# A change to a kernel

A Trainium2 kernel in raw Bass. Each change is traced through the code before it is run; then its result is given, and at the end why.

## The inputs

From the reference program:

~~~python
kernel_name = 'mk_adaln_d1_jaxref_r8_2f0ffc'
~~~

The reference program's inputs, by name, type and shape:

~~~text
L0_attn_x: float32 [4, 1024, 128]
L0_attn_Wq: float32 [128, 128]
L0_attn_Wk: float32 [32, 128]
L0_attn_Wv: float32 [32, 128]
L0_attn_Wo: float32 [128, 128]
L0_attn_q_norm_w: float32 [8]
L0_attn_k_norm_w: float32 [8]
L0_ffn_W1: float32 [8, 128, 512]
L0_ffn_b1: float32 [8, 512]
L0_ffn_W2: float32 [8, 512, 128]
L0_ffn_b2: float32 [8, 128]
L0_c: float32 [4, 128]
L0_wmod: float32 [128, 768]
~~~

## The kernel

This version passes the check below. Parts that the changes do not touch are left out, as marked.

~~~python
from contextlib import ExitStack
import numpy as np
import concourse.bass as bass
from concourse import mybir
ALU = mybir.AluOpType
ACT = mybir.ActivationFunctionType
F32 = mybir.dt.float32
BF16 = mybir.dt.bfloat16
I32 = mybir.dt.int32
AX = mybir.AxisListType
P = 128
NB, SEQ, D = 4, 1024, 128
NH, NKV, HD = 16, 4, 8
REP = NH // NKV
NQK = NH + NKV
NE, DFF = 8, 512
NC = DFF // P
QB = 512
TU = QB // P
TB = SEQ // P
NPIECE = 3
KR = NPIECE * NPIECE * HD
CAP = 30.0
SCALE = float(HD) ** -0.5
LN_EPS, RMS_EPS = 1e-5, 1e-6
QKVW = (NH + 2 * NKV) * HD
VW = 32
RING = 4
KB_OF = (TU, 2 * TU)
SLOTS_OF = (NKV * KB_OF[0], NKV * KB_OF[1])
SLOTS = sum(SLOTS_OF)
assert SLOTS % RING == 0 and SLOTS_OF[0] % RING == 0
SETUP_USES = 1 + NB
PREP = ["stat", "root", "xn", "lnT", "qkv0", "qkv1", "square", "rms", "rroot", "heads", "spin_q", "spin_k",
        "qT", "qT2", "kT", "kT2"]
WITH_BANK = {"lnT", "qkv0", "qkv1", "qT", "kT", "turn", "oT", "wo", "rank", "hsT", "ffn", "w8", "b2"}
STEPS = (2 * QB + NE * (P - 1)) // P
QUARTERS = -(-STEPS // TU)
WROW = 2 * DFF + NC
WRING = 4
LEAD = 2
NOW = 7
def prep_items(half):
    return [(what, half, None) for what in PREP]
CHAIN = ["oT", "wo", "stat2", "root2", "xn2", "pick", "pick2", "rank", "place", "steps"]
def quarter_steps(q):
    return min(TU, STEPS - TU * q)
def experts(steps, following):
    out = []
    ahead = steps + following
    for j, (u, back) in enumerate(steps):
        items = []
        if u == 0 and j == 0:
            items.append(("hsT", 0, back))
        if u == STEPS - 1 and j + 1 < len(steps):
            items.append(("hsT", 0, steps[j + 1][1]))
        if (u + 1) % TU == 0 and u + 1 < STEPS:
            items.append(("hsT", (u + 1) // TU, back))
        items.append(("ffn", u, back))
        if j + LEAD < len(ahead):
            items.append(("weights", *ahead[j + LEAD]))
        if u == STEPS - 1:
            items.append(("end", 0, back))
        out.append(items)
    return out
EARLY = [(u, 2) for u in range(NOW, STEPS)]
LATE = [(u, 2) for u in range(STEPS)] + [(u, 1) for u in range(NOW)]
FIRST = [(u, 1) for u in range(NOW)]
TAIL = [(u, 2) for u in range(NOW, STEPS)] + [(u, 1) for u in range(STEPS)]
def shift(steps):
    return [(u, back - 1) for u, back in steps[:LEAD]]
def plan(kind, qb, prep=None):
    nkb, n = KB_OF[qb], SLOTS_OF[qb]
    at = [[] for _ in range(n)]
    def put(slot, *items):
        at[min(slot, n - 1)] += items
    for k in range(NKV - 1):
        put((k + 1) * nkb + 1, ("turn", k, 0))
    if prep:
        half, start, count = prep
        for i, item in enumerate(prep_items(half)):
            put(start + i * count // len(PREP), item)
        put(start + count + 2, ("v", half, None))
    if (kind, qb) == ("first", 0):
        return at
    put(1, ("turn", NKV - 1, 1))
    if qb and kind != "first":
        put(1, ("w8", 0, 3))
        put(2, ("b2", 0, 3))
    for what, slot in zip(CHAIN, (2, 3, 3, 4, 4, 5, 5, 6, 6, 6)):
        put(slot, (what, 0, 1))
    for t in range(TU):
        put(7 + t // 2, ("scatter", t, 1))
    put(9, ("sorted", 0, 1))
    if kind == "first":
        steps, first, last = FIRST, 18, n
        put(10, ("weights", 0, 1), ("weights", 1, 1))
        following = shift(EARLY)
    elif qb == 0:
        steps, first, last = EARLY, 0, 13
        following = shift(LATE)
    else:
        steps, first, last = LATE, 0, n
        following = shift(EARLY)
    for j, items in enumerate(experts(steps, following)):
        slot = first + j * (last - first) // len(steps)
        for item in items:
            if item[0] == "end":
                put(slot + 1, item)
                for t in range(TU):
                    put(slot + 2 + t // 2, ("gather", t, item[2]))
                if qb:
                    put(slot + 6, ("w8", 0, item[2]), ("b2", 0, item[2]))
            elif item[0] == "hsT" and at[slot] and at[slot][-1][0] == "end":
                put(slot, item)
            else:
                put(slot, item)
    return at
PLAN = {
    ("first", 0): plan("first", 0, (1, 0, 11)),
    ("first", 1): plan("first", 1, (0, 7, 22)),
    ("mid", 0): plan("mid", 0, (1, 0, 11)),
    ("mid", 1): plan("mid", 1, (0, 7, 22)),
    ("last", 0): plan("last", 0, (1, 0, 11)),
    ("last", 1): plan("last", 1),
}
def tail():
    steps = experts(TAIL, [])
    held, own = steps[:STEPS - NOW], steps[STEPS - NOW:]
    out = [("turn", NKV - 1, 1)] + held[0]
    chain = [(what, 0, 1) for what in CHAIN]
    out += chain[:2] + held[1] + chain[2:5] + held[2] + chain[5:7] + held[3] + chain[7:]
    for t in range(TU):
        out += [("scatter", t, 1)] + held[4 + t - 4 * (t > 3)] * (t < 3)
    out.append(("sorted", 0, 1))
    out += held[7]
    for j, items in enumerate(own):
        out += items
        if 2 <= j < 2 + TU:
            out.append(("gather", j - 2, 2))
        if j == 9:
            out += [("w8", 0, 2), ("b2", 0, 2)]
    out += [("w8", 0, 1)] + [("gather", t, 1) for t in range(TU)] + [("b2", 0, 1)]
    return out
PLAN_TAIL = tail()
for steps_first, steps_next in ((("first", 1), EARLY), (("mid", 1), EARLY), (("last", 1), TAIL)):
    banked = [i for slot in PLAN[steps_first] for i in slot if i[0] in WITH_BANK]
    assert banked[-1] == ("ffn", NOW - 1, 1) and steps_next[0][0] == NOW
def uses(items):
    return sum(i[0] in WITH_BANK for i in items)
def uses_of(p):
    return sum(uses(s) for s in p)
USES_SETUP = SETUP_USES + uses(prep_items(0))
USES = {kind: uses_of(PLAN[kind, 0]) + uses_of(PLAN[kind, 1]) for kind in ("first", "mid", "last")}
assert USES["mid"] % 2 == 0
def use_base(kind, qb, i):
    if kind == "setup":
        return 0
    base = USES_SETUP + (uses_of(PLAN[kind, 0]) if qb == 1 else 0)
    if kind == "mid":
        base += USES["first"] + i * USES["mid"]
    if kind in ("last", "tail"):
        base += USES["first"] + (NB - 2) * USES["mid"] + (USES["last"] if kind == "tail" else 0)
    return base
def slot_base(b, qb):
    return b * SLOTS + qb * SLOTS_OF[0]
def slot_shape(qb, l):
    kv, kb = divmod(l, KB_OF[qb])
    d = kb - TU * qb
    return kv, kb, max(d, 0) * P, d >= 0
def diagonals(qb, l):
    return sum(slot_shape(qb, i)[3] for i in range(l))
def unit_of(b, qb, back):
    half = (qb - back) % 2
    return b - (back - qb + half) // 2, half, 2 * b + qb - back
def spread(ap, axis, n):
    shape = list(ap.shape)
    assert shape[axis] == 1
    shape[axis] = n
    return ap.broadcast_to(tuple(shape))
def wait(eng, sem, value):
    if isinstance(value, int) and value <= 0:
        return
    eng.wait_ge(sem, value)
CHAIN_LOOP = 178
def adaln_block(nc, x, wqkv, wo, q_w, k_w, weights, b2, c, wmod, rope, out, chain_counts):
    ctx = ExitStack()
    with ctx:
        def sb(name, shape, dt=F32):
            return ctx.enter_context(nc.sbuf_tensor(name, shape, dt))
        def ps(name, shape, dt=F32):
            return ctx.enter_context(nc.psum_tensor(name, shape, dt))
        def sem(name):
            return ctx.enter_context(nc.semaphore(name))
# ... lines 195 to 209 left out
        Q = [sb(f"q_stack{i}", [KR, NH, QB], BF16) for i in range(2)]
        K = [sb(f"k_stack{i}", [KR, i + 1, NKV, QB], BF16) for i in range(2)]
        V = [sb(f"v_pad{i}", [P, KB_OF[i], NKV, VW]) for i in range(2)]
# ... lines 213 to 246 left out
        w8 = sb("w8", [P, 2, TU, NE])
# ... lines 248 to 259 left out
        ends = sb("ends", [P, NE])
# ... lines 261 to 263 left out
        place = sb("place", [P, 2, 2, TU], I32)
# ... lines 265 to 276 left out
        q_dram = nc.dram_tensor("q_dram", (NB, 2, NPIECE, HD, NH, QB), BF16, kind="Internal").ap()
        k_dram = nc.dram_tensor("k_dram", (NB, 2, NPIECE, HD, NKV, QB), BF16, kind="Internal").ap()
        h_dram = [nc.dram_tensor(f"h_dram{i}", (STEPS * P, D), F32, kind="Internal").ap() for i in range(2)]
        y_dram = [nc.dram_tensor(f"y_dram{i}", (STEPS * P, D), F32, kind="Internal").ap() for i in range(2)]
# ... lines 281 to 291 left out
        s_chain = sem("s_chain")
# ... lines 293 to 307 left out
        s_place = sem("s_place")
# ... lines 309 to 318 left out
        s_gathered = sem("s_gathered")
        s_sum = sem("s_sum")
        s_out = sem("s_out")
        def ds(i, n):
            return slice(i, i + n) if isinstance(i, int) else bass.ds(i, n)
        STORES = 2 * NPIECE
        LOADS = (NPIECE + 1, NPIECE + 2)
        CONSTS = 14
        block = ctx.enter_context(nc.Block())
        @block.sync
        def _(sp):
# ... lines 330 to 338 left out
            sp.dma_start(x_all[:, TU:, :], xt[:, TU:, :]).then_inc(s_x, 16)
            sp.dma_start(b2_sb[:, :], b2).then_inc(s_b2, 16)
            sp.wait_ge(s_zero, 1)
            for i in range(2):
                sp.dma_start(h_dram[i].rearrange("(s p) d -> p s d", p=P), spread(y_sb[:, 0, 0:1, :], 1, STEPS)) \
                    .then_inc(s_h_zero, 16)
            def store_pieces(b, half):
                sp.wait_ge(s_split, 2 * (2 * b + half) + 2)
                sp.sem_inc(s_alone, 1)
                for i in range(NPIECE):
                    for dst, src in ((k_dram, k_pieces), (q_dram, q_pieces)):
                        dst = dst[ds(b, 1), half, i, :, :, :].rearrange("a d h t -> h (a d) t")
                        sp.dma_start(dst, src[:, i, :]).then_inc(s_stored, 16)
            def load_stacks(b, qb):
                sp.wait_ge(s_stored, 16 * STORES * (2 * b + qb + 1))
                sp.sem_inc(s_alone, 1)
                wait(sp, s_scored, 2 * (slot_base(b, 0) if qb else slot_base(b, 0) - SLOTS_OF[1]))
                sp.sem_inc(s_alone, 1)
                for half in range(qb + 1):
                    src = k_dram[ds(b, 1), half, :, :, :, :].rearrange("a j d h t -> a (j d) (h t)")
                    sp.dma_start(K[qb][:, half, :, :], spread(src, 0, NPIECE)).then_inc(s_stack[qb], 16)
                for i in range(NPIECE):
                    src = q_dram[ds(b, 1), qb, i, :, :, :].rearrange("a d h t -> a d (h t)")
                    rows = slice(i * NPIECE * HD, (i + 1) * NPIECE * HD)
                    sp.dma_start(Q[qb][rows, :, :], spread(src, 0, NPIECE)).then_inc(s_stack[qb], 16)
            xo = out.rearrange("b (t p) d -> p (b t) d", p=P)
            def store_out(b, qb):
                sp.wait_ge(s_sum, 2 * b + qb + 2)
                sp.sem_inc(s_alone, 1)
                here = ds(b * TB + qb * TU, TU)
                sp.dma_start(xo[:, here, :], x_all[:, here, :]).then_inc(s_out, 16)
            def load_sorted(qb, unit):
                sp.wait_ge(s_scattered, 16 * 2 * TU * (unit + 1))
                sp.sem_inc(s_alone, 1)
                wait(sp, s_turned, QUARTERS * unit)
                sp.sem_inc(s_alone, 1)
                sp.dma_start(h_sorted[:, :, :], h_dram[qb].rearrange("(s p) d -> p s d", p=P)).then_inc(s_sorted, 16)
            def store_y(qb, unit, q):
                sp.wait_ge(s_y_free, QUARTERS * unit + q + 1)
                sp.sem_inc(s_alone, 1)
                if q == 0:
                    wait(sp, s_sum, unit)
                    sp.sem_inc(s_alone, 1)
                n = quarter_steps(q)
                rows = y_dram[qb][q * TU * P:(q * TU + n) * P, :]
                sp.dma_start(rows.rearrange("(s p) d -> p s d", p=P), y_sb[:, q % 2, 0:n, :]).then_inc(s_y_stored[q % 2], 16)
            def do(item, b, qb):
                kind, which, back = item
                if kind == "kT2":
                    b = b if which else b + 1
                    store_pieces(b, which)
                    load_stacks(b, which)
                if back is None:
                    return
                ub, uqb, unit = unit_of(b, qb, back)
                if kind == "sorted":
                    load_sorted(uqb, unit)
                if kind == "ffn" and which and which % TU == 0:
                    store_y(uqb, unit, which // TU - 1)
                if kind == "end":
                    store_y(uqb, unit, QUARTERS - 1)
                if kind == "b2":
                    store_out(ub, uqb)
            def phase(b, qb, kind):
                for slot in PLAN[kind, qb]:
                    for item in slot:
                        do(item, b, qb)
            store_pieces(0, 0)
            load_stacks(0, 0)
            for qb in range(2):
                phase(0, qb, "first")
            with sp.Fori(0, NB - 2) as i:
                for qb in range(2):
                    phase(i + 1, qb, "mid")
            for qb in range(2):
                phase(NB - 1, qb, "last")
# ... lines 415 to 418 left out
        def _(pool):
            own = [0]
            def done(ins):
                own[0] += 1
                ins.then_inc(s_const, 1)
            done(nc.gpsimd.memset(ident[:, :], 0.0))
# ... lines 425 to 431 left out
            for v in V:
                done(nc.gpsimd.memset(v[:, :, :, :], 0.0))
            pool.wait_ge(s_const, own[0])
            done(nc.gpsimd.affine_select(out=ident[:, :], in_=ident[:, :], compare_op=ALU.not_equal, fill=1.0, base=0,
                                         pattern=[[-1, P]], channel_multiplier=1))
# ... lines 437 to 440 left out
            for v in V:
                done(nc.gpsimd.memset(v[:, :, :, HD:HD + 1], 1.0))
            pool.wait_ge(s_const, own[0])
            pool.wait_ge(s_rope_in, 48)
            for n in range(2):
                w = spread(qk_w[:, n:n + 1, :], 1, TB)
                nc.gpsimd.tensor_tensor(rope_w[:, 0, n, :, :], rope_sb[:, 0, :, :], w, ALU.mult).then_inc(s_tables, 1)
                for half in range(2):
                    here = slice(half * HD // 2, (half + 1) * HD // 2)
                    there = slice((1 - half) * HD // 2, (2 - half) * HD // 2)
                    nc.gpsimd.tensor_tensor(rope_w[:, 1, n, :, here], rope_sb[:, 1, :, here],
                                            w[:, :, there], ALU.mult).then_inc(s_tables, 1)
            def pad_values(b, qb):
                pool.wait_ge(s_roped, 2 * b + qb + 1)
                wait(pool, s_pv, slot_base(b, 0) if qb else slot_base(b, 0) - SLOTS_OF[1])
                pool.sem_inc(s_alone, 1)
                src = qkv[:, 0:KB_OF[qb], NQK * HD:].rearrange("p t (k d) -> p t k d", d=HD)
                nc.gpsimd.tensor_copy(V[qb][:, :, :, 0:HD], src).then_inc(s_v[qb], 1)
            def pool_wait(sem, value):
                wait(pool, sem, value)
                pool.sem_inc(s_alone, 1)
            def scatter(qb, unit, t):
                if t == 0:
                    pool_wait(s_xn2, unit + 1)
                    pool_wait(s_place, unit + 1)
                    pool_wait(s_sorted, 16 * unit)
                for j in range(2):
                    to = bass.IndirectOffsetOnAxis(place[:, qb, j, t:t + 1], 0)
                    nc.gpsimd.indirect_dma_start(h_dram[qb], to, xn2[:, t, :], None).then_inc(s_scattered, 16)
            def load_weights(qb, unit, u):
                pool_wait(s_w_row, unit + 1)
                had = u - WRING if u >= WRING else max(range(u, STEPS, WRING)) - STEPS
                pool_wait(s_h1_used, STEPS * unit + had + 1)
                row = bass.IndirectOffsetOnAxis(w_row[:, qb, u:u + 1], 0)
                nc.gpsimd.indirect_dma_start(w_ring[:, u % WRING, :], None, weights, row).then_inc(s_weights[u % WRING], 16)
            def gather(qb, unit, t):
                if t == 0:
                    for i in range(2):
                        pool_wait(s_y_stored[i], 16 * (QUARTERS // 2 * (unit + 1) + 1))
                    pool_wait(s_sum, unit + 1)
                for j in range(2):
                    at = bass.IndirectOffsetOnAxis(place[:, qb, j, t:t + 1], 0)
                    nc.gpsimd.indirect_dma_start(y_tok[:, j, t, :], None, y_dram[qb], at).then_inc(s_gathered, 16)
            def do(item, b, qb):
                kind, which, back = item
                if kind == "v":
                    pad_values(b if which else b + 1, which)
                if back is None:
                    return
                _, uqb, unit = unit_of(b, qb, back)
                if kind == "scatter":
                    scatter(uqb, unit, which)
                if kind == "weights":
                    load_weights(uqb, unit, which)
                if kind == "gather":
                    gather(uqb, unit, which)
            def phase(b, qb, items):
                for l in range(SLOTS_OF[qb]):
                    g = slot_base(b, qb) + l
                    kv, kb, off, diagonal = slot_shape(qb, l)
                    if diagonal:
                        pool.wait_ge(s_exp, g + 1)
                        pool.sem_inc(s_alone, 1)
                        tri = probs[:, l % RING, :, off:off + P]
                        nc.gpsimd.affine_select(out=tri, in_=tri, compare_op=ALU.is_ge, fill=0.0, base=0,
                                                pattern=[[0, REP], [1, P]], channel_multiplier=-1).then_inc(s_masked, 1)
                    for item in items[l]:
                        do(item, b, qb)
            pool.sem_inc(s_sorted, 16)
            pool.sem_inc(s_sum, 1)
            for i in range(2):
                pool.sem_inc(s_y_stored[i], 16)
            pad_values(0, 0)
            phase(0, 0, PLAN["first", 0])
            pool.wait_ge(s_h_zero, 32)
            phase(0, 1, PLAN["first", 1])
            with pool.Fori(0, NB - 2) as i:
                for qb in range(2):
                    phase(i + 1, qb, PLAN["mid", qb])
            for qb in range(2):
                phase(NB - 1, qb, PLAN["last", qb])
# ... lines 522 to 542 left out
            def exponential(b, qb, l):
                g = slot_base(b, qb) + l
                _, _, off, _ = slot_shape(qb, l)
                p = probs[:, l % RING, :, off:QB]
                act.wait_ge(s_tanh, 2 * g + 2)
                nc.scalar.activation(p, p, ACT.Exp, scale=CAP).then_inc(s_exp, 1)
            def phase(b, qb, last=False):
                n = SLOTS_OF[qb]
                for l in range(n):
                    if l + 1 < n:
                        cap(b, qb, l + 1)
                    elif not last:
                        cap(b + qb, 1 - qb, 0)
                    exponential(b, qb, l)
# ... lines 557 to 565 left out
        def _(pe):
            use = {}
            def begin(kind, qb=0, i=0):
                use.update(base=use_base(kind, qb, i), n=0, parity=use_base(kind, qb, 0) % 2)
            def take():
                n = use["base"] + use["n"]
                wait(pe, s_bank_free, n - 1)
                p = bank[:, (use["parity"] + use["n"]) % 2, :]
                use["n"] += 1
                return p, n
            def read_of(n):
                pe.wait_ge(s_bank_free, n + 1)
            def transposes(p, src_of, rows=P):
                for t in range(TU):
                    last = nc.tensor.transpose(p[0:rows, t * P:(t + 1) * P], src_of(t), ident[:, :])
                last.then_inc(s_bank_full, 1)
            begin("setup")
            pe.wait_ge(s_small, 16 * 4)
            pe.wait_ge(s_const, CONSTS)
            pe.wait_ge(s_silu, 1)
            p, _ = take()
            for i in range(6):
                last = nc.tensor.matmul(p[:, i * NB:(i + 1) * NB], wmod_sb[:, i * D:(i + 1) * D], silu_w[:, 2, :],
                                        start=True, stop=True)
            last.then_inc(s_bank_full, 1)
            def prep(item, b, marks):
                kind, half, _ = item
                if kind == "lnT":
                    pe.wait_ge(s_xn, 2 * b + half + 1)
                    p, n = take()
                    transposes(p, lambda t: xn[:, t, :])
                    marks[kind] = n
                if kind in ("qkv0", "qkv1"):
                    if kind == "qkv0":
                        read_of(marks["lnT"])
                    p, n = take()
                    for t in range(2):
                        i = 2 * (kind == "qkv1") + t
                        last = nc.tensor.matmul(p[:, t * QKVW:(t + 1) * QKVW], h_t[:, i * P:(i + 1) * P], wqkv_t[:, :],
                                                start=True, stop=True)
                    last.then_inc(s_bank_full, 1)
                if kind in ("qT", "kT"):
                    pe.wait_ge(s_roped, 2 * b + half + 1)
                    p, n = take()
                    if kind == "qT":
                        transposes(p, lambda t: rot_b[:, t, 0:NH * HD])
                    else:
                        transposes(p, lambda t: k_rot[:, t, :], rows=NKV * HD)
            def qk(b, qb, l):
                g = slot_base(b, qb) + l
                kv, kb, off, _ = slot_shape(qb, l)
                if l == 0:
                    pe.wait_ge(s_stack[qb], 16 * LOADS[qb] * (b + 1))
                for hh in range(REP):
                    if hh % 2 == 0:
                        wait(pe, s_tanh, 2 * (g - 1) + hh // 2 + 1)
                    last = nc.tensor.matmul(scores[:, hh, off:QB], K[qb][:, kb // TU, kv, kb % TU * P:(kb % TU + 1) * P],
                                            Q[qb][:, kv * REP + hh, off:QB], start=True, stop=True)
                    if hh % 2:
                        last.then_inc(s_scored, 1)
            def pv(b, qb, l):
                g = slot_base(b, qb) + l
                kv, kb, off, diagonal = slot_shape(qb, l)
                if l == 0:
                    pe.wait_ge(s_v[qb], b + 1)
                if kb == 0:
                    wait(pe, s_o, b * 2 * NKV + qb * NKV + kv)
                if diagonal:
                    pe.wait_ge(s_masked, b * 2 * NKV * TU + diagonals(0, qb * SLOTS_OF[0]) + diagonals(qb, l) + 1)
                else:
                    pe.wait_ge(s_exp, g + 1)
                for hh in range(REP):
                    last = nc.tensor.matmul(o_ps[32 * hh:32 * hh + VW, off:QB], V[qb][:, kb, kv, :],
                                            probs[:, l % RING, hh, off:QB], start=(kb == 0),
                                            stop=(kb == KB_OF[qb] - 1))
                last.then_inc(s_pv, 1)
            def finish(item, own_b, own_qb, marks):
                kind, which, back = item
                b, qb, unit = unit_of(own_b, own_qb, back)
                if kind == "turn":
                    k = which
                    pe.wait_ge(s_o, unit * NKV + k + 1)
                    p, n = take()
                    transposes(p, lambda t: o_sb[:, k % 2, t * P:(t + 1) * P])
# ... lines 650 to 688 left out
                if kind == "ffn":
                    u, q = which, which // TU
                    if u % TU == 0:
                        read_of(marks["hsT", q])
                    pe.wait_ge(s_weights[u % WRING], 16 * (len(range(u % WRING, STEPS, WRING)) * unit + u // WRING + 1))
                    p, n = take()
                    for ch in range(NC):
# ... lines 696 to 698 left out
                    if u:
                        second(u - 1, unit, marks["ffn"])
                    marks["ffn"] = n
                if kind == "end":
                    second(STEPS - 1, unit, marks["ffn"])
            def second(u, unit, n):
                read_of(n)
                if u % TU == 0:
                    wait(pe, s_y_free, QUARTERS * unit + u // TU)
                for ch in range(NC):
                    last = nc.tensor.matmul(y_ps[:, u % TU, :], h1[:, u % 2, ch, :],
                                            w_ring[:, u % WRING, DFF + ch * D:DFF + (ch + 1) * D],
                                            start=(ch == 0), stop=(ch == NC - 1))
                last.then_inc(s_h1_used, 1)
            def phase(b, qb, kind, i=0):
                begin(kind, qb, i)
                n, marks = SLOTS_OF[qb], dict(ffn=use["base"] - 1)
                items = PLAN[kind, qb]
                before = (b, 0) if qb else (b - 1, 1)
                for l in range(n):
                    if l + 1 < n:
                        qk(b, qb, l + 1)
                    elif (kind, qb) != ("last", 1):
                        qk(b + qb, 1 - qb, 0)
                    if l:
                        pv(b, qb, l - 1)
                    elif (kind, qb) != ("first", 0):
                        pv(*before, SLOTS_OF[before[1]] - 1)
                    for item in items[l]:
                        if item[0] in PREP:
                            prep(item, b if item[1] else b + 1, marks)
                        elif item[2] is not None:
                            finish(item, b, qb, marks)
            marks = {}
            for item in prep_items(0):
                if item[0] in WITH_BANK:
                    prep(item, 0, marks)
            pe.wait_ge(s_silu, 2)
            for b in range(NB):
                p, _ = take()
                nc.tensor.matmul(p[:, :], silu_bc[:, b, :], wmod_sb[:, 2 * D:], start=True, stop=True).then_inc(s_bank_full, 1)
            assert use["n"] == USES_SETUP
            qk(0, 0, 0)
            phase(0, 0, "first")
            pe.wait_ge(s_b2, 16)
            phase(0, 1, "first")
            with pe.Fori(0, NB - 2) as i:
                for qb in range(2):
                    phase(i + 1, qb, "mid", i)
            for qb in range(2):
                phase(NB - 1, qb, "last")
            pv(NB - 1, 1, SLOTS_OF[1] - 1)
            begin("tail")
            marks = dict(ffn=use["base"] - 1)
            for item in PLAN_TAIL:
                finish(item, NB, 0, marks)
        @block.vector
        def _(dve):
            v = nc.vector
            use, chain = {}, dict(base=0, n=0)
            def link(ins, plain=False):
                chain["n"] += 1
                ins.then_inc(s_chain, 1)
                dve.wait_ge(s_chain, chain["base"] + chain["n"])
                if plain:
                    dve.sem_inc(s_alone, 1)
            def begin(kind, qb=0, i=0):
                use.update(base=use_base(kind, qb, i), n=0, parity=use_base(kind, qb, 0) % 2)
            def full():
                dve.wait_ge(s_bank_full, use["base"] + use["n"] + 1)
                p = bank[:, (use["parity"] + use["n"]) % 2, :]
                use["n"] += 1
                return p
            def rsqrt(y, val, n):
                a, i = nw_a[:, 0:n], nw_i[:, 0:n]
                link(v.tensor_scalar(i, val.bitcast(I32), 1, None, ALU.logical_shift_right))
                link(v.tensor_scalar(y.bitcast(I32), i, -1.0, float(0x5F3759DF), ALU.mult, ALU.add))
                for _ in range(3):
                    link(v.scalar_tensor_tensor(out=a, in0=y, scalar=-0.5, in1=y, op0=ALU.mult, op1=ALU.mult))
                    link(v.tensor_tensor(a, a, val, ALU.mult))
                    link(v.scalar_tensor_tensor(out=y, in0=a, scalar=1.5, in1=y, op0=ALU.add, op1=ALU.mult))
            begin("setup")
            dve.wait_ge(s_exp0, 1)
            link(v.tensor_scalar(silu_w[:, 1, :], silu_w[:, 0, :], 1.0, None, ALU.add))
            link(v.reciprocal(silu_w[:, 1, :], silu_w[:, 1, :]))
            v.tensor_tensor(silu_w[:, 2, :], c_t[:, :], silu_w[:, 1, :], ALU.mult).then_inc(s_silu, 1)
            dve.wait_ge(s_silu, 1)
            v.tensor_copy(silu_bc[:, :, :], spread(silu_w[:, 2, :].rearrange("p (b a) -> p b a", a=1), 2, P)).then_inc(s_silu, 1)
            p = full()
            link(v.tensor_copy(mod_t[:, :, :], p[:, 0:6 * NB].rearrange("p (i b) -> p i b", b=NB)))
            for i in (1, 4):
                link(v.tensor_scalar(mod_t[:, i, :], mod_t[:, i, :], 1.0, None, ALU.add))
            v.tensor_copy(nw_a[:, 0:1], mod_t[:, 0, 0:1]).then_inc(s_bank_free, 1)
            def prep(item, b):
                kind, half, _ = item
                here = slice(half * TU, (half + 1) * TU)
                part = qkv[:, here, 0:NQK * HD]
                q_cols, k_cols, hh = slice(0, NH * HD), slice(NH * HD, NQK * HD), HD // 2
                def heads(ap):
                    return ap.rearrange("p t (h d) -> p t h d", d=HD)
                def table(f, n, count, cols=slice(0, HD)):
                    return spread(rope_w[:, f, n, here, cols].rearrange("p t (a d) -> p t a d", a=1), 2, count)
                def turned(src, n, count):
                    a, r = heads(rot_a[:, :, src]), heads(rot_b[:, :, src])
                    v.tensor_tensor(r[:, :, :, 0:hh], a[:, :, :, hh:], table(1, n, count, slice(0, hh)), ALU.mult)
                    link(v.tensor_tensor(r[:, :, :, hh:], a[:, :, :, 0:hh], table(1, n, count, slice(hh, HD)), ALU.mult))
                    link(v.tensor_tensor(a, a, table(0, n, count), ALU.mult))
                if kind == "stat":
                    for t in range(TU):
                        last = v.bn_stats(stats[:, t, :], x_all[:, ds(b * TB + half * TU + t, 1), :])
                    link(last, plain=True)
                    for t in range(TU):
                        last = v.bn_aggr(mean_var[:, t, :], stats[:, t, :])
                    link(last)
                if kind == "root":
                    link(v.tensor_scalar(var_e[:, :], mean_var[:, :, 1], LN_EPS, None, ALU.add))
                    rsqrt(rstd[:, :], var_e[:, :], TU)
                if kind == "xn":
                    for t in range(TU):
                        last = v.tensor_scalar(xn[:, t, :], x_all[:, ds(b * TB + half * TU + t, 1), :],
                                               mean_var[:, t, 0:1], rstd[:, t:t + 1], ALU.subtract, ALU.mult)
                    last.then_inc(s_xn, 1)
# ... lines 821 to 849 left out
                if kind in ("qT", "kT"):
                    p, pieces, rows = (full(), q_pieces, P) if kind == "qT" else (full(), k_pieces, NKV * HD)
                    if kind == "qT":
                        wait(dve, s_stored, 16 * STORES * (2 * b + half))
                    p, left = p[0:rows, :], rest[0:rows, :]
                    link(v.tensor_copy(pieces[:, 0, :], p))
# ... lines 856 to 862 left out
            def evacuate(b, qb, k):
                g = slot_base(b, qb) + (k + 1) * KB_OF[qb]
                dve.wait_ge(s_pv, g)
                v.tensor_copy(o_sb[:, k % 2, :], o_ps[:, :]).then_inc(s_o, 1)
            def keep_y(unit, q):
                n = quarter_steps(q)
                dve.wait_ge(s_h1_used, STEPS * unit + q * TU + n)
                dve.wait_ge(s_y_stored[q % 2], 16 * (QUARTERS // 2 * unit + q // 2 + 1))
                v.tensor_copy(y_sb[:, q % 2, 0:n, :], y_ps[:, 0:n, :]).then_inc(s_y_free, 1)
            def finish(item, own_b, own_qb):
                kind, which, back = item
                b, qb, unit = unit_of(own_b, own_qb, back)
# ... lines 875 to 918 left out
                if kind == "pick2":
# ... lines 920 to 927 left out
                    link(v.tensor_scalar(near[:, :, :], near[:, :, :], NE - 1, None, ALU.bitwise_and))
                    v.tensor_scalar(w8[:, qb, :, :], near[:, :, :], 1.0, 0.5, ALU.is_le, ALU.mult).then_inc(s_w8, 1)
                if kind == "rank":
                    v.tensor_copy(rank[:, :, :, :].rearrange("p i t e -> p (i t e)"), full()[:, 0:2 * TU * NE]) \
# ... lines 932 to 954 left out
                if kind == "steps":
# ... lines 956 to 958 left out
                    link(v.tensor_scalar(of_step[:, :], of_step[:, :], float(NE - 1), float(P), ALU.min, ALU.mult))
                    v.tensor_scalar(w_row[:, qb, :], of_step[:, :], row_no[:, 0:1], None, ALU.add).then_inc(s_w_row, 1)
                if kind == "hsT":
                    q, w = which, quarter_steps(which) * P
                    p = full()
                    wait(dve, s_h1_used, STEPS * unit + ((q - 1) * TU if q >= 2 else (QUARTERS - 1) * TU - STEPS if q == 0 else 0))
                    v.tensor_scalar(h2_t[:, q % 2, 0:w], p[:, 0:w], mod_t[:, 4, ds(b, 1)], mod_t[:, 3, ds(b, 1)],
                                    ALU.mult, ALU.add).then_inc(s_bank_free, 1)
# ... lines 967 to 969 left out
                if kind == "b2":
# ... lines 971 to 979 left out
                    v.tensor_tensor(res, res, y0, ALU.add).then_inc(s_sum, 1)
                if kind == "ffn":
                    u, p = which, full()
                    if u < 2:
                        wait(dve, s_h1_used, STEPS * unit)
                    else:
                        dve.wait_ge(s_h1_used, STEPS * unit + u - 1)
                    for ch in range(NC):
                        last = v.tensor_scalar(h1[:, u % 2, ch, :], p[:, ch * P:(ch + 1) * P],
                                               w_ring[:, u % WRING, 2 * DFF + ch:2 * DFF + ch + 1], 0.0, ALU.add, ALU.max)
                    last.then_inc(s_bank_free, 1)
                    if u and u % TU == 0:
                        keep_y(unit, u // TU - 1)
                if kind == "end":
                    keep_y(unit, QUARTERS - 1)
            def phase(b, qb, kind, i=0):
                begin(kind, qb, i)
                items = PLAN[kind, qb]
                before = (b, 0) if qb else (b - 1, 1)
                nkb = KB_OF[qb]
                for l in range(SLOTS_OF[qb]):
                    if l == 0 and (kind, qb) != ("first", 0):
                        evacuate(*before, NKV - 1)
                    elif l and l % nkb == 0:
                        evacuate(b, qb, l // nkb - 1)
                    for item in items[l]:
                        if item[0] in PREP:
                            prep(item, b if item[1] else b + 1)
                        elif item[2] is not None:
                            finish(item, b, qb)
            dve.wait_ge(s_const, CONSTS)
            v.tensor_copy(step_no[:, :, :], step_i[:, :, :])
            link(v.tensor_copy(row_no[:, :], row_i[:, :]))
            dve.wait_ge(s_x0, 16)
            for item in prep_items(0):
                prep(item, 0)
            for b in range(NB):
                p = full()
                v.tensor_copy(gates[:, b, 0, :], p[:, 0:D])
                v.tensor_copy(gates[:, b, 1, :], p[:, 3 * D:4 * D])
                v.tensor_copy(mod_pick[:, b, 0, :], p[:, D:D + 2])
                v.tensor_scalar(mod_pick[:, b, 1, :], p[:, 2 * D:2 * D + 2], 1.0, None, ALU.add).then_inc(s_bank_free, 1)
                dve.wait_ge(s_bank_free, use["base"] + use["n"])
            for b in range(0, NB, 2):
                g = gates[:, b:b + 2, :, :].rearrange("p b i d -> p (b i d)")
                size = y_tok[:, 0, :, :].rearrange("p t d -> p (t d)")
                link(v.scalar_tensor_tensor(out=size, in0=g, scalar=-1.0, in1=g, op0=ALU.mult, op1=ALU.max))
                link(v.tensor_scalar(size, size, 0.25, None, ALU.max))
                link(v.tensor_scalar(g, g, 0.0, 2.0, ALU.is_ge, ALU.mult))
                link(v.scalar_tensor_tensor(out=g, in0=g, scalar=-1.0, in1=size, op0=ALU.add, op1=ALU.mult))
            dve.wait_ge(s_x, 16)
            phase(0, 0, "first")
            dve.wait_ge(s_h_zero, 32)
            phase(0, 1, "first")
            before_loop = chain["n"]
            with dve.Fori(0, NB - 2) as i:
                chain.update(base=before_loop + i * CHAIN_LOOP, n=0)
                for qb in range(2):
                    phase(i + 1, qb, "mid", i)
                chain_counts["loop"] = chain["n"]
            chain.update(base=before_loop + (NB - 2) * CHAIN_LOOP, n=0)
            for qb in range(2):
                phase(NB - 1, qb, "last")
            evacuate(NB - 1, 1, NKV - 1)
            begin("tail")
            for item in PLAN_TAIL:
                finish(item, NB, 0)
def rope_tables():
    inv = (np.float32(1.0) / np.float32(10000.0) ** (np.arange(0, HD, 2, dtype=np.float32) / np.float32(HD))).astype(np.float32)
    angle = np.outer(np.arange(SEQ, dtype=np.float32), inv).astype(np.float32)
    angle = np.concatenate([angle, angle], axis=-1)
    sign = np.where(np.arange(HD) < HD // 2, -1.0, 1.0).astype(np.float32)
    return np.stack([np.cos(angle), np.sin(angle) * sign]).astype(np.float32)
def kernel(**inputs):
# ... lines 1054 to 1073 left out
    args = [nc.dram_tensor(n, a.shape, mybir.dt.from_np(a.dtype), kind="ExternalInput").ap() for n, a in arrays.items()]
    args.append(nc.dram_tensor("out", (NB, SEQ, D), F32, kind="ExternalOutput").ap())
# ... lines 1076 to 1081 left out
~~~

## The check

Each version is built for the chip and then run in the instruction-level simulator with its race detector on. The run must end, and the outputs must be finite and agree with the reference within bounds. A version can fail by a data race, a semaphore race, a deadlock, NaN or inf, wrong values, a read of memory that it has not written, or a refusal by the build. The simulator fills memory that was never written with NaN and refuses most reads of bytes that still belong to an earlier tile. The race detector takes semaphore waits and drains, with what follows from them, as order. Queue order serves between TensorE's matmuls and transposes, except in the row-tile case below; on another engine it does not order a compute instruction's write after an earlier compute instruction's read, whatever the distance. It also counts as data races, when nothing orders them, two engines on one PSUM bank and 32-partition quadrant, reads included; two matmuls from different row tiles of one tiling mode into one bank and quadrant; and two Pool instructions in which different Q7 cores both read or both write the same 16 partitions, the cores being counted from each operand's start partition. A wait on an engine's compute instruction covers its earlier compute instructions. Most reads of SBUF or PSUM bytes last written under another tensor's name are refused, padding included.

## Change 1, to the kernel above

~~~diff
--- before.py
+++ after.py
@@ -40,9 +40,13 @@
 WRING = 4
 LEAD = 2
 NOW = 7
-def prep_items(half):
-    return [(what, half, None) for what in PREP]
+def prep_items(back):
+    return [(what, 0, back) for what in PREP]
 CHAIN = ["oT", "wo", "stat2", "root2", "xn2", "pick", "pick2", "rank", "place", "steps"]
+def slot_shape(qb, l):
+    kv, kb = divmod(l, KB_OF[qb])
+    d = kb - TU * qb
+    return kv, kb, max(d, 0) * P, d >= 0
 def quarter_steps(q):
     return min(TU, STEPS - TU * q)
 def experts(steps, following):
@@ -65,87 +69,84 @@
     return out
 EARLY = [(u, 2) for u in range(NOW, STEPS)]
 LATE = [(u, 2) for u in range(STEPS)] + [(u, 1) for u in range(NOW)]
+LATEST = [(u, back) for back in (2, 1) for u in range(STEPS)]
 FIRST = [(u, 1) for u in range(NOW)]
-TAIL = [(u, 2) for u in range(NOW, STEPS)] + [(u, 1) for u in range(STEPS)]
+TAIL = [(u, 1) for u in range(STEPS)]
 def shift(steps):
     return [(u, back - 1) for u, back in steps[:LEAD]]
-def plan(kind, qb, prep=None):
+def plan(kind, qb):
     nkb, n = KB_OF[qb], SLOTS_OF[qb]
     at = [[] for _ in range(n)]
     def put(slot, *items):
         at[min(slot, n - 1)] += items
+    def along(count, first, last):
+        long = [QB - slot_shape(qb, l)[2] for l in range(first, last)]
+        ends = np.cumsum(long)
+        return [first + int(np.searchsorted(ends, (j + 0.5) * ends[-1] / count)) for j in range(count)]
     for k in range(NKV - 1):
         put((k + 1) * nkb + 1, ("turn", k, 0))
-    if prep:
-        half, start, count = prep
-        for i, item in enumerate(prep_items(half)):
-            put(start + i * count // len(PREP), item)
-        put(start + count + 2, ("v", half, None))
     if (kind, qb) == ("first", 0):
+        for slot, item in zip(along(len(PREP), 0, 12), prep_items(-1)):
+            put(slot, item)
+        put(13, ("stacks", 0, -1), ("v", 0, -1))
         return at
+    if qb == 0:
+        put(0, ("stacks", 0, -1))
+        put(8, ("v", 0, -1))
+    elif kind != "last":
+        for back, first, last in ((-1, 2, 15), (-2, 15, 30)):
+            for slot, item in zip(along(len(PREP), first, last), prep_items(back)):
+                put(slot, item)
+        put(18, ("stacks", 0, -1))
+        put(30, ("v", 0, -1))
     put(1, ("turn", NKV - 1, 1))
-    if qb and kind != "first":
-        put(1, ("w8", 0, 3))
-        put(2, ("b2", 0, 3))
-    for what, slot in zip(CHAIN, (2, 3, 3, 4, 4, 5, 5, 6, 6, 6)):
+    for what, slot in zip(CHAIN, (2, 3, 3, 4, 4, 5, 5, 6, 7, 7) if qb else (2, 3, 4, 4, 5, 5, 6, 7, 7, 7)):
         put(slot, (what, 0, 1))
     for t in range(TU):
-        put(7 + t // 2, ("scatter", t, 1))
-    put(9, ("sorted", 0, 1))
+        put(8 + t, ("scatter", t, 1))
+    put(12, ("sorted", 0, 1))
+    if qb and kind != "first":
+        for t in range(TU):
+            put(t, ("gather", t, 3))
+        put(2, ("w8", 0, 3))
+        put(6, ("b2", 0, 3))
+    following = shift(EARLY)
     if kind == "first":
         steps, first, last = FIRST, 18, n
-        put(10, ("weights", 0, 1), ("weights", 1, 1))
-        following = shift(EARLY)
+        put(12, ("weights", 0, 1), ("weights", 1, 1))
     elif qb == 0:
-        steps, first, last = EARLY, 0, 13
+        steps, first, last = EARLY, 0, n
         following = shift(LATE)
+    elif kind == "mid":
+        steps, first, last = LATE, 0, n
     else:
-        steps, first, last = LATE, 0, n
-        following = shift(EARLY)
-    for j, items in enumerate(experts(steps, following)):
-        slot = first + j * (last - first) // len(steps)
-        for item in items:
-            if item[0] == "end":
-                put(slot + 1, item)
-                for t in range(TU):
-                    put(slot + 2 + t // 2, ("gather", t, item[2]))
-                if qb:
-                    put(slot + 6, ("w8", 0, item[2]), ("b2", 0, item[2]))
-            elif item[0] == "hsT" and at[slot] and at[slot][-1][0] == "end":
-                put(slot, item)
-            else:
-                put(slot, item)
+        steps, first, last = LATEST, 0, n
+        following = []
+    for slot, items in zip(along(len(steps), first, last), experts(steps, following)):
+        put(slot, *items)
+        if qb and items[-1][0] == "end" and items[-1][2] == 2:
+            for t in range(TU):
+                put(slot + 2 + t, ("gather", t, 2))
+            put(slot + 8, ("w8", 0, 2), ("b2", 0, 2))
     return at
 PLAN = {
-    ("first", 0): plan("first", 0, (1, 0, 11)),
-    ("first", 1): plan("first", 1, (0, 7, 22)),
-    ("mid", 0): plan("mid", 0, (1, 0, 11)),
-    ("mid", 1): plan("mid", 1, (0, 7, 22)),
-    ("last", 0): plan("last", 0, (1, 0, 11)),
-    ("last", 1): plan("last", 1),
+    (kind, qb): plan(kind, qb) for kind in ("first", "mid", "last") for qb in range(2)
 }
 def tail():
-    steps = experts(TAIL, [])
-    held, own = steps[:STEPS - NOW], steps[STEPS - NOW:]
-    out = [("turn", NKV - 1, 1)] + held[0]
-    chain = [(what, 0, 1) for what in CHAIN]
-    out += chain[:2] + held[1] + chain[2:5] + held[2] + chain[5:7] + held[3] + chain[7:]
-    for t in range(TU):
-        out += [("scatter", t, 1)] + held[4 + t - 4 * (t > 3)] * (t < 3)
-    out.append(("sorted", 0, 1))
-    out += held[7]
-    for j, items in enumerate(own):
+    out = [("turn", NKV - 1, 1)]
+    out += [("gather", t, 2) for t in range(TU)]
+    out += [(what, 0, 1) for what in CHAIN]
+    out += [("weights", u, 1) for u in range(LEAD)]
+    out += [("scatter", t, 1) for t in range(TU)]
+    out += [("sorted", 0, 1), ("w8", 0, 2), ("b2", 0, 2)]
+    for items in experts(TAIL, []):
         out += items
-        if 2 <= j < 2 + TU:
-            out.append(("gather", j - 2, 2))
-        if j == 9:
-            out += [("w8", 0, 2), ("b2", 0, 2)]
-    out += [("w8", 0, 1)] + [("gather", t, 1) for t in range(TU)] + [("b2", 0, 1)]
+    out += [("gather", t, 1) for t in range(TU)] + [("w8", 0, 1), ("b2", 0, 1)]
     return out
 PLAN_TAIL = tail()
-for steps_first, steps_next in ((("first", 1), EARLY), (("mid", 1), EARLY), (("last", 1), TAIL)):
-    banked = [i for slot in PLAN[steps_first] for i in slot if i[0] in WITH_BANK]
-    assert banked[-1] == ("ffn", NOW - 1, 1) and steps_next[0][0] == NOW
+for phase_of in (("first", 1), ("mid", 1)):
+    banked = [i for slot in PLAN[phase_of] for i in slot if i[0] in WITH_BANK]
+    assert banked[-1] == ("ffn", NOW - 1, 1)
 def uses(items):
     return sum(i[0] in WITH_BANK for i in items)
 def uses_of(p):
@@ -164,10 +165,6 @@
     return base
 def slot_base(b, qb):
     return b * SLOTS + qb * SLOTS_OF[0]
-def slot_shape(qb, l):
-    kv, kb = divmod(l, KB_OF[qb])
-    d = kb - TU * qb
-    return kv, kb, max(d, 0) * P, d >= 0
 def diagonals(qb, l):
     return sum(slot_shape(qb, i)[3] for i in range(l))
 def unit_of(b, qb, back):
@@ -384,13 +381,11 @@
                 sp.dma_start(rows.rearrange("(s p) d -> p s d", p=P), y_sb[:, q % 2, 0:n, :]).then_inc(s_y_stored[q % 2], 16)
             def do(item, b, qb):
                 kind, which, back = item
+                ub, uqb, unit = unit_of(b, qb, back)
                 if kind == "kT2":
-                    b = b if which else b + 1
-                    store_pieces(b, which)
-                    load_stacks(b, which)
-                if back is None:
-                    return
-                ub, uqb, unit = unit_of(b, qb, back)
+                    store_pieces(ub, uqb)
+                if kind == "stacks":
+                    load_stacks(ub, uqb)
                 if kind == "sorted":
                     load_sorted(uqb, unit)
                 if kind == "ffn" and which and which % TU == 0:
@@ -483,11 +478,9 @@
                     nc.gpsimd.indirect_dma_start(y_tok[:, j, t, :], None, y_dram[qb], at).then_inc(s_gathered, 16)
             def do(item, b, qb):
                 kind, which, back = item
+                ub, uqb, unit = unit_of(b, qb, back)
                 if kind == "v":
-                    pad_values(b if which else b + 1, which)
-                if back is None:
-                    return
-                _, uqb, unit = unit_of(b, qb, back)
+                    pad_values(ub, uqb)
                 if kind == "scatter":
                     scatter(uqb, unit, which)
                 if kind == "weights":
@@ -588,8 +581,9 @@
                 last = nc.tensor.matmul(p[:, i * NB:(i + 1) * NB], wmod_sb[:, i * D:(i + 1) * D], silu_w[:, 2, :],
                                         start=True, stop=True)
             last.then_inc(s_bank_full, 1)
-            def prep(item, b, marks):
-                kind, half, _ = item
+            def prep(item, own_b, own_qb, marks):
+                kind = item[0]
+                b, half, _ = unit_of(own_b, own_qb, item[2])
                 if kind == "lnT":
                     pe.wait_ge(s_xn, 2 * b + half + 1)
                     p, n = take()
@@ -726,13 +720,13 @@
                         pv(*before, SLOTS_OF[before[1]] - 1)
                     for item in items[l]:
                         if item[0] in PREP:
-                            prep(item, b if item[1] else b + 1, marks)
-                        elif item[2] is not None:
+                            prep(item, b, qb, marks)
+                        else:
                             finish(item, b, qb, marks)
             marks = {}
             for item in prep_items(0):
                 if item[0] in WITH_BANK:
-                    prep(item, 0, marks)
+                    prep(item, 0, 0, marks)
             pe.wait_ge(s_silu, 2)
             for b in range(NB):
                 p, _ = take()
@@ -789,8 +783,9 @@
             for i in (1, 4):
                 link(v.tensor_scalar(mod_t[:, i, :], mod_t[:, i, :], 1.0, None, ALU.add))
             v.tensor_copy(nw_a[:, 0:1], mod_t[:, 0, 0:1]).then_inc(s_bank_free, 1)
-            def prep(item, b):
-                kind, half, _ = item
+            def prep(item, own_b, own_qb):
+                kind = item[0]
+                b, half, _ = unit_of(own_b, own_qb, item[2])
                 here = slice(half * TU, (half + 1) * TU)
                 part = qkv[:, here, 0:NQK * HD]
                 q_cols, k_cols, hh = slice(0, NH * HD), slice(NH * HD, NQK * HD), HD // 2
@@ -1004,15 +999,15 @@
                         evacuate(b, qb, l // nkb - 1)
                     for item in items[l]:
                         if item[0] in PREP:
-                            prep(item, b if item[1] else b + 1)
-                        elif item[2] is not None:
+                            prep(item, b, qb)
+                        else:
                             finish(item, b, qb)
             dve.wait_ge(s_const, CONSTS)
             v.tensor_copy(step_no[:, :, :], step_i[:, :, :])
             link(v.tensor_copy(row_no[:, :], row_i[:, :]))
             dve.wait_ge(s_x0, 16)
             for item in prep_items(0):
-                prep(item, 0)
+                prep(item, 0, 0)
             for b in range(NB):
                 p = full()
                 v.tensor_copy(gates[:, b, 0, :], p[:, 0:D])
~~~

### Trace

1. The diff by hunk:
   - `prep_items(back)`: items carry a back offset instead of a half. `slot_shape` moves up.
   - Step lists: `LATEST` is added, and `TAIL` becomes 15 steps with back 1.
   - `plan`: `along` weights slots by length. Preparation moves to `first,0` (back -1) and to `first,1`/`mid,1` (backs -1 and -2). `stacks` becomes an item, and `v` now carries a back offset. Chain, scatter and sorted slots shift. Gathers of the even unit move to the next phase with back 3.
   - `tail` is rewritten, and the closing asserts are cut to two phases.
   - SP `do`: `kT2` only stores; `stacks` loads Q and K.
   - Pool `do`: `v` goes through `unit_of`.
   - PE and DVE `prep` take (own_b, own_qb), and `finish` receives every other item.

2. Which unit does each preparation name? `unit_of` gives half=(qb-back)%2 and batch b-(back-qb+half)//2.
   - (0,0,0) gives batch 0, half 0 for setup.
   - (0,0,-1) gives half 1, batch 0-(0)//2=0.
   - (b,1,-1) gives half 0, batch b-(-2)//2=b+1.
   - (b,1,-2) gives half 1, batch b-(-2)//2=b+1.
   - (b,0,-1), used by `stacks` and `v`, gives (b, half 1).
   
   The last prepared batch is 3, from mid b=2. Every half is prepared exactly once, in order.

3. Do the counts survive? STEPS=2040//128=15 and QUARTERS=4. Bank uses in a mid iteration are 8 turns, 10 for preparation, 6 for oT/wo/rank, 4 for w8/b2, 8 hsT and 30 ffn: 66, which is even. A mid iteration holds the same items as before, two preparations, two chains and two w8/b2, so the link total behind `CHAIN_LOOP = 178` does not move. PE `take` and DVE `full` walk the same lists.

4. Is ffn 6 the last banked item of `mid,1`, as `marks = dict(ffn=use["base"] - 1)` needs? Phase lengths sum to 13312 and 22 steps are 605 apart; j=21 sits at 13009, slot 30. Back -2 preparation ends by slot 29, turn 2 is at 25 and w8/b2 at 28. For `first,1`, j=6 falls at 5230 of 5632, slot 29; preparation items in that slot were put earlier. Both asserts hold. LATE, LATEST and TAIL begin at u=0, where `if u:` skips `second`.

5. Stacks. `load_stacks(b+1,0)` at SP slot 18 follows `store_pieces(b+1,0)`, since back -1 preparation lies in 2..14. Its wait is 96*(2(b+1)+1), and half-1 stores are issued later on SP (slot about 29), so they cannot fill the count. `load_stacks(b,1)` at (b,0) slot 0 waits 96*(2b+2) and `s_scored` 2*slot_base(b,0), the end of the earlier user of K[1] and Q[1]. PE needs `s_stack[1]` only at slot 15. Could half 1 overwrite pieces still being stored? `wait(dve, s_stored, 16 * STORES * (2 * b + half))` stands before q_pieces are written, and covers all six earlier DMAs.

6. qkv and V. `pad_values(b+1,0)` reads blocks 0..3 while DVE may write blocks 4..7 of the same batch: disjoint. `pad_values(b,1)` at (b,0) slot 8 reads all eight after `s_roped` 2b+2, and waits `s_pv` slot_base(b,0); the last such pv is issued at PE l=0. The next write of half 0 is at (b,1); its wait is in the left-out part of `prep`. The order of halves that such a wait guards is unchanged.

7. Gathers deferred to (b,1). Unit 2b-2 has place[:,0] and y_dram[0]. Does the chain of unit 2b overwrite place[:,0] while the Pool gathers of slots 0..3 read it? The qb=1 chain slots put rank at 6 and place at 7; `b2` back 3 is put at slot 6, after rank. DVE therefore meets b2, the consumer of the gathers, before place (its gather wait is left out). w8[:,0] is rewritten by pick2 at slot 5, and `w8` at slot 2 comes earlier on PE and DVE through its bank. y_dram[0] is next written by `store_y` q=0 of unit 2b, at j=19, behind `wait(sp, s_sum, unit)` with 2b: starting from 1, that means unit 2b-2 is summed. That closes it.

8. Gather waits: `s_y_stored[i]` at 16*(2*(unit+1)+1). Can the next unit's stores reach that value instead? Its q0 store needs `keep_y`, which waits 16*(2*(unit+1)+1) itself for parity 0, and likewise for parity 1. No premature increment exists. `s_sum` unit+1 keeps y_tok from being reused: unit 2b-1 gathers at slots 22..25 after b2 at 6.

9. Deadlock at `sorted`, (b,1) slot 12: SP waits `s_turned` 4*2b, which needs hsT q3 of unit 2b-1 at j=11 (6959, slot 16). Does anything before slot 16 need later SP work? keep_y q2 is at j=12, slot 17, and uses the q0 store from slot 5. The qT of back -2 is far later. Nothing does. In (b,0), hsT q3 is at j=4, slot 8, before 12. In `last,1`, j=11 is slot 11 and hsT 0 of the next unit is j=14, slot 14, after sorted.

10. Weight ring. Weights for u+2 at step u need `second(u-2)`, issued at the PE step before. Wrap case: weights 0 at j=13 need STEPS*unit-2, that is `second(12)`, issued in ffn 13 of the same slot; its weights came at j=11. `s_w_row` comes from steps at slot 7, before slot 18 (mid) or 13 (last). Pool applies its mask before the items of a slot, so PE gets its masks.

11. Tail: gather back 2 with own_b=4 is unit 6, place[:,0]; the chain writes place[:,1], w8[:,1], w_row[:,1] for unit 7. Weights 0 and 1 wait `s_w_row` 8, and DVE reaches steps without needing scatters of unit 7. `store_y` q0 waits `s_sum` 7, met by unit 5 inside `last,1`. w8/b2 of unit 6 follow, then unit 7's.

12. `v` and `stacks` now enter PE and DVE `finish`; the printed branches test kind by name, as they already do for "sorted". Lines between are left out, as are the w8/b2 bodies, between which slots 2 to 6 now put chain items.

13. Weighing: the riskiest access is the late gather through place[:,0] against the next place write. The slot 6 `b2` ahead of the slot 7 `place` orders it, and `s_sum` guards y_dram. No printed line yields a cycle, a miscount or an unordered pair; the remaining doubt is in the unseen bodies. The forecast is a pass.

Verdict before the run: it passes the check (chance of passing: 80 in 100).

### Result

The version passed the check.

## Why change 1 passed

A near version failed with a data race:

~~~text
RaceCondition: Single-core race (core 0)
WRITE(place) without proper synchronization with prior op READ(place) that updates s_gathered to 112, but this WRITE only waited on s_gathered >= 96.
Prior Instruction I-959 :  PL DMACopy out=[dt.float32@y_tok_set+384:[[1024, 128], [1, 128]]] in=[dt.float32@y_dram0_set:[[128, 1920], [1, 128]], dt.int32@place_set+3:[[16, 128], [1, 1]], R[Pool_last_index_957]] queue=qPoolDynamic mode=Copy oob_is_err=True cce_op=AluOpType.bypass single_packet=False ant_dge_precooked=False  update:S[s_gathered]+=16
[cut]
~~~

From that version to this one:

~~~diff
--- before.py
+++ after.py
@@ -101,5 +101,5 @@
         put(30, ("v", 0, -1))
     put(1, ("turn", NKV - 1, 1))
-    for what, slot in zip(CHAIN, (2, 3, 3, 4, 4, 5, 5, 6, 6, 6) if qb else (2, 3, 4, 4, 5, 5, 6, 7, 7, 7)):
+    for what, slot in zip(CHAIN, (2, 3, 3, 4, 4, 5, 5, 6, 7, 7) if qb else (2, 3, 4, 4, 5, 5, 6, 7, 7, 7)):
         put(slot, (what, 0, 1))
     for t in range(TU):
@@ -109,5 +109,6 @@
         for t in range(TU):
             put(t, ("gather", t, 3))
-        put(6, ("w8", 0, 3), ("b2", 0, 3))
+        put(2, ("w8", 0, 3))
+        put(6, ("b2", 0, 3))
     following = shift(EARLY)
     if kind == "first":
~~~

The tightest new spot is unit 2b-2: its gathers now run in phase (b,1), slots 0 to 3, through `place[:, qb, j, t:t + 1]` with qb 0. In the same phase DVE rewrites that half of `place` for unit 2b.

In this version DVE meets `put(6, ("b2", 0, 3))` before the `place` item, which the chain tuple `(2, 3, 3, 4, 4, 5, 5, 6, 7, 7)` puts at slot 7.

In the near version the tuple ended `6, 6, 6`. The chain is put before b2, so `place` preceded b2 within slot 6. The message names that pair: a WRITE(place) that waited only on `s_gathered >= 96`, against a READ of `place_set+3` that raises it to 112, the seventh of a unit's eight gathers. The missing order is the completion of a DMA on the Pool queue; the message points to the rule, that the write must be ordered after the reader's own completion, here by a wait that covers its count.

b2's gather wait is in left-out lines; likely it asks for all eight. Where the 96 came from is not printed.

Moving `w8` back 3 to slot 2 likewise puts it ahead of `pick2` at slot 5, which rewrites `w8[:, qb, :, :]`. In the near version it came after, at slot 6; no message shows that effect.

In the earlier kernel b2 back 3 stood at slot 2 and `place` at slot 6.

On a chip. No chip run of this version is shown, and a pass in the simulator leaves that open.

The trace in hindsight. The forecast was right. Step 7 decided it: it put `b2` at slot 6 after rank and `place` at slot 7, which is exactly the difference the near version's message turns on. It also placed `w8` at slot 2 before pick2 at slot 5.

Recounted: 66 bank uses, 13312 and slot 30, 5230 and slot 29, 6959 and slot 16, and the `s_sum` value 7 all hold.

Step 7 rested on b2's unseen gather wait, step 6 on an unseen wait in `prep`, and step 12 on unseen branches. The pass settles these doubts for the simulator. Step 10's remark on masks considered only order within a slot, not a Pool item blocking the next slot's mask; the run ended, so no such hang arose.

To carry over. When a schedule change defers an indirect DMA to a later phase, check that the engine rewriting its index tile passes the consumer's completion wait first, including the order of items put into one slot.
